# A change to a kernel

A Trainium2 kernel in raw Bass. Each change is traced through the code before it is run; then its result is given, and at the end why.

## The inputs

From the reference program:

~~~python
kernel_name = 'mk_cond_seq_d1_seqx_r2_49be34'
~~~

The reference program's inputs, by name, type and shape:

~~~text
x: float32 [2, 2048, 512]
cond_1024: float32 [2, 512]
L0_cond_norm_g: float32 [512]
L0_cond_norm_b: float32 [512]
L0_cond_Wq: float32 [512, 512]
L0_cond_bq: float32 [512]
L0_cond_Wk: float32 [512, 512]
L0_cond_bk: float32 [512]
L0_cond_Wv: float32 [512, 512]
L0_cond_bv: float32 [512]
L0_cond_emb_W: float32 [512, 1024]
L0_cond_emb_b: float32 [1024]
L0_cond_sn_g: float32 [512]
L0_cond_sn_b: float32 [512]
L0_cond_out_W: float32 [512, 512]
L0_cond_out_b: float32 [512]
~~~

## The kernel

This version passes the check below. Parts that the changes do not touch are left out, as marked.

~~~python
import math
from contextlib import ExitStack
import concourse.bass as bass
from concourse import mybir
F32 = mybir.dt.float32
F16 = mybir.dt.float16
I32 = mybir.dt.int32
ALU = mybir.AluOpType
ACT = mybir.ActivationFunctionType
AX = mybir.AxisListType
P = 128
HEADS = 16
EPS = 1e-5
Z_SCALE = 256.0
EK_SHIFT = 15 * math.log(2.0)
TOP = 8192.0
# ... lines 17 to 21 left out
def linear_attention_block(nc, x, cond, norm_g, norm_b, Wq, bq, Wk, bk, Wv, bv, emb_W, emb_b,
                           sn_g, sn_b, out_W, out_b, out):
    B, T, D = x.shape
    C = D // P
# ... lines 26 to 35 stand in the diff
        return w.rearrange("(j p) n -> p j n", p=P)
    def rows(v):
        return v.rearrange("(j p) -> j p", p=P)
    with ExitStack() as ctx:
        def sb(name, shape, dt=F32):
            return ctx.enter_context(nc.sbuf_tensor(name, shape, dt))
        def sem(name):
            return ctx.enter_context(nc.semaphore(name))
        wk = sb("wk", [P, 2, C, D], F16)
        wq = sb("wq", [P, 2, C, D], F16)
        wo = sb("wo", [P, 2, C, D], F16)
        wv = sb("wv", [P, C, D])
        NB = 3 + 4 * B
        wide = sb("wide", [P, NB, D])
        kb_row, qb_row, vb_row = wide[:, 0, :], wide[:, 1, :], wide[:, 2, :]
        def batch_row(kind, b):
            return wide[:, 3 + 4 * b + kind, :]
        MUL, ADD, GOB, GATE = range(4)
        ident = sb("ident", [P, P])
        ident16 = sb("ident16", [P, P], F16)
        ones = sb("ones", [P, P])
        z256 = sb("z256", [P, 1])
        cols = sb("cols", [P, NR])
# ... lines 59 to 74 stand in the diff
        zh = sb("zh", [P, 2 * NP, D], F16)
        zl = sb("zl", [P, 2 * NP, D], F16)
        zT = sb("zT", [P, 2 * NP, 2, C, P], F16)
        k_all = sb("k_all", [P, NP, 2, D])
        x_in = sb("x_in", [P, 4, 2, D])
        z_sb = sb("z_sb", [P, 2, 2, D])
# ... lines 81 to 104 left out
        spot = sb("spot", [P, 2, 1])
# ... lines 106 to 108 left out
        spare = k_all[:, :, :, :].rearrange("p i u c -> p (i u c)")
        PAIR = 2 * D
        t_sb = spare[:, 0:PAIR].rearrange("p (u c) -> p u c", u=2)
# ... lines 112 to 138 stand in the diff
            return isinstance(g, int) and g < n
        def ahead(i, g, u, n):
# ... lines 141 to 143 left out
        def over_tiles(eng, b, peel, step):
# ... lines 145 to 148 left out
            with eng.Fori(peel, NP - 3) as i:
                for u in range(2):
                    step(i, i + first, u)
        def over_pairs(eng, b, peel, end, step):
# ... lines 153 to 155 left out
                step(i, first + i)
            with eng.Fori(peeled, end) as i:
# ... lines 158 to 185 stand in the diff
                    sp.wait_ge(S["z_ready"], 2 * g - 6)
                sp.dma_start(x_in[:, g % 4, :, :], x_v[g]).then_inc(S["x_in_done"], 16)
            def load_residual(g):
                if not starts(g, 1):
                    sp.wait_ge(S["xr_in"], 16 * g)
                sp.dma_start(xr[:, g % 4, :, :], x_v[g]).then_inc(S["xr_in"], 16)
            def store(g):
                if not starts(g, 1):
                    sp.wait_ge(S["stored"], 16 * g)
                sp.wait_ge(S["out_ready"], 2 * g + 2)
                sp.dma_start(out_v[g], fo[:, g % 2, :, :]).then_inc(S["stored"], 16)
            for b in range(B):
                first = b * NP
                for i in range(4, NP):
                    load_x(first + i)
# ... lines 201 to 206 stand in the diff
                def step(i, g):
                    store(g)
                    load_residual(g + 4)
                if b + 1 < B:
                    sp.wait_ge(S["g_pair"], first + NP)
                    load_x(first + NP + 2)
                    load_x(first + NP + 3)
                over_pairs(sp, b, 1, NP - 4, step)
                for i in range(NP - 4, NP):
                    store(first + i)
            sp.wait_ge(S["stored"], 16 * B * NP)
        @block.gpsimd
        def _(pool):
# ... lines 220 to 222 left out
            pool.affine_select(out=ident[:, :], in_=ident[:, :], compare_op=ALU.not_equal, fill=1.0, base=0,
                               pattern=[[-1, P]], channel_multiplier=1).then_inc(S["const_ready"], 1)
            pool.wait_ge(S["const_ready"], 3)
            pool.tensor_copy(ident16[:, :], ident[:, :]).then_inc(S["const_ready"], 1)
            def low_z(g, i):
                pool.wait_ge(S["zh_ready"], g + 1)
                pool.tensor_tensor(zl[:, bass.ts(i, 2), :], z_sb[:, g % 2, :, :], zh[:, bass.ts(i, 2), :],
                                   ALU.subtract).then_inc(S["zl_ready"], 1)
            def sub_max(g, i):
                if not starts(g, 2):
                    pool.wait_ge(S["s_done"], g - 1)
                    pool.wait_ge(S["ekl_ready"], g - 1)
# ... lines 235 to 240 stand in the diff
                m = q_max[:, g % 2, u, :].rearrange("p (h o) -> p h o", o=1)
                pool.tensor_tensor(q, q, m.broadcast_to([P, HEADS, DH]), ALU.subtract).then_inc(S["qsub_done"], 1)
            def modulate(g, u, b):
                pool.wait_ge(S["n_ready"], 2 * g + u + 1)
                y = y_sb[:, g % 2, u, :]
                pool.tensor_tensor(y, y, batch_row(MUL, b), ALU.mult).then_inc(S["mul_ready"], 1)
            def residual(g, u, b):
                pool.wait_ge(S["xr_in"], 16 * g + 16)
                r = xr[:, g % 4, u, :]
                pool.tensor_tensor(r, r, batch_row(GOB, b), ALU.add).then_inc(S["xg_ready"], 1)
# ... lines 251 to 259 left out
            for b in range(B):
# ... lines 261 to 267 left out
                with pool.Fori(2, NP) as i:
                    low_z(i + first, i)
                pool.wait_ge(S["kT_done"], b + 1)
                pool.memset(acc[:, :, :], 0.0).then_inc(S["acc_cleared"], 1)
                pool.wait_ge(S["mrow_ready"], b + 1)
                if b > 0:
                    pool.wait_ge(S["ctx_done"], b)
                if b == 0:
                    pool.wait_ge(S["emb_done"], 1)
                sub_max(first, 0)
                sub_max(first + 1, 1)
# ... lines 279 to 286 stand in the diff
                for u in range(4):
                    sub_q_max(first + u // 2, u % 2)
                if b == 0:
                    pool.wait_ge(S["wide_in"], 16)
# ... lines 291 to 303 left out
                for i in range(NP - 3, NP + 1):
                    step(i, first + i, 0)
# ... lines 306 to 313 stand in the diff
                    act.wait_ge(S["stored"], 16 * g - 16)
                act.activation(fo[:, g % 2, u, :], ps[:, OUT_BANK, :], ACT.Identity,
                               scale=inv_o[:, b:b + 1]).then_inc(S["fin_ready"], 1)
            def normalise_z(g):
                act.wait_ge(S["stat_ready_z"], g + 1)
                if not starts(g, 2):
                    act.wait_ge(S["zl_ready"], g - 1)
                for u in range(2):
                    act.activation(z_sb[:, g % 2, u, :], x_in[:, g % 4, u, :], ACT.Identity,
                                   bias=z_nmr[:, g % 2, u:u + 1],
                                   scale=root[:, g % 2, u:u + 1]).then_inc(S["z_ready"], 1)
# ... lines 325 to 327 left out
            def keep_zT(g, i, u):
                if u == 0:
                    act.wait_ge(S["t_done"], 2 * g + 2)
                act.activation(zT[:, 2 * i + u, :, :, :].rearrange("p s j c -> p (s j c)"), ps16[:, Q_BANK + u, :],
                               ACT.Copy).then_inc(S["zT_ready"], 1)
# ... lines 333 to 350 left out
            def normalise_y(g, u):
                act.wait_ge(S["ystat_ready"], 2 * g + u + 1)
                y = y_sb[:, g % 2, u, :]
                act.activation(y, y, ACT.Identity, bias=y_nmr[:, g % 2, u:u + 1],
                               scale=y_root[:, g % 2, u:u + 1]).then_inc(S["n_ready"], 1)
            def tanh_h(g, u):
                act.wait_ge(S["cols_ready"], 1)
                act.wait_ge(S["h_ready"], 2 * g + u + 1)
                act.activation(t_sb[:, u, :], y_sb[:, g % 2, u, :], ACT.Tanh, scale=0.5).then_inc(S["tanh_ready"], 1)
            def high_s(g, u, b):
                act.wait_ge(S["sT_done"], 2 * g + u + 1)
                if not starts(g, 1):
# ... lines 363 to 380 stand in the diff
                    normalise_z(g + 2)
                    high_z(g + 2, i + 2)
                    for u in range(2):
                        keep_zT(g + 1, i + 1, u)
                over_pairs(act, b, 1, NP - 2, step_a)
# ... lines 386 to 404 stand in the diff
                act.activation(gT[:, 0:2, :], ps[:, G_BANK:G_BANK + 2, :], ACT.Copy).then_inc(S["gT_ready"], 1)
                def step(i, g, u):
# ... lines 407 to 431 left out
        def _(dve):
# ... lines 433 to 473 left out
            def front(g):
                for u in range(2):
                    stats_x(g, u)
                aggregate_x(g)
                halve_x(g)
                guess_x(g)
                for n in range(3):
                    square_x(g, n)
                    root_x(g, n)
                finish_x(g)
# ... lines 484 to 492 left out
                dve.tensor_tensor(acc[:, u, :], acc[:, u, :], k_all[:, i, u, :], ALU.max).then_inc(S["kmax_done"], 1)
# ... lines 494 to 502 left out
            def keep_q(g, u):
                dve.wait_ge(S["q_done"], 2 * g + u + 1)
                if not starts(g, 2):
                    dve.wait_ge(S["eqT_done"], 2 * g + u - 3)
                dve.scalar_tensor_tensor(out=q_sb[:, g % 2, u, :], in0=ps[:, Q_BANK + u, :], scalar=inv_q[:, 0:1],
                                         in1=qb_row, op0=ALU.mult, op1=ALU.add).then_inc(S["q_evac"], 1)
            def max_q(g, u):
                dve.wait_ge(S["q_evac"], 2 * g + u + 1)
                dve.tensor_reduce(q_max[:, g % 2, u, :], q_sb[:, g % 2, u, :].rearrange("p (h d) -> p h d", d=DH),
                                  AX.X, ALU.max).then_inc(S["qmax_done"], 1)
# ... lines 513 to 557 left out
                dve.tensor_tensor(y, y, batch_row(ADD, b), ALU.add).then_inc(S["h_ready"], 1)
# ... lines 559 to 563 left out
            def low_s(g, u, b):
                dve.wait_ge(S["sh_ready"], 2 * g + u + 1)
                dve.scalar_tensor_tensor(out=sT[:, 1, u, :, :].rearrange("p j c -> p (j c)"), in0=ps[:, ST_BANK, :],
                                         scalar=top_r[:, 3 + b:4 + b],
                                         in1=sT[:, 0, u, :, :].rearrange("p j c -> p (j c)"), op0=ALU.mult,
                                         op1=ALU.subtract).then_inc(S["sl_ready"], 1)
            done = [0]
            def link(ins):
                done[0] += 1
                ins.then_inc(S["setup_step"], 1)
                dve.wait_ge(S["setup_step"], done[0])
# ... lines 575 to 662 stand in the diff
                    dve.wait_ge(S["stored"], 16 * first)
                dve.wait_ge(S["acc_cleared"], 2 * b + 1)
# ... lines 665 to 686 left out
                step_a(NP - 4, first + NP - 4, False)
                for i in range(NP - 3, NP):
# ... lines 689 to 695 stand in the diff
                dve.wait_ge(S["ctx_step"], 6 * b + 1)
                dve.tensor_tensor(m_diag[:, :, :], ident[:, :].rearrange("p (o c) -> p o c", o=1).broadcast_to([P, C, P]),
                                  m_col[:, :].rearrange("p (j o) -> p j o", o=1).broadcast_to([P, C, P]),
# ... lines 699 to 720 stand in the diff
                dve.reciprocal(r_s[:, :], ps[:, CTX_BANK + 1, 0:C]).then_inc(S["ctx_step"], 1)
                dve.wait_ge(S["ctx_step"], 6 * b + 2)
                dve.wait_ge(S["ctx_done"], b + 1)
                for r in range(HC):
                    q = slice(r * DH, (r + 1) * DH)
                    last = dve.tensor_tensor(
                        ctx_bd[q, :, r, 0:DH], ps[q, CTX_BANK, :].rearrange("p (j c) -> p j c", j=C)[:, :, q],
                        r_s[q, :].rearrange("p (j o) -> p j o", o=1).broadcast_to([DH, C, DH]), ALU.mult)
                    last.then_inc(S["ctx_step"], 1)
                dve.wait_ge(S["ctx_step"], 6 * b + 6)
                for r in range(HC):
                    q = slice(r * DH, (r + 1) * DH)
                    last = dve.tensor_tensor(
# ... lines 734 to 788 left out
        def _(pe):
            def three(out_ap, high, low, w, ready=None):
                n = 0
                for s, part in ((0, high), (1, high), (0, low)):
                    for j in range(C):
                        last = pe.matmul(out_ap, part(j), w[:, s, j, :], start=(n == 0), stop=(n == 3 * C - 1))
                        n += 1
                last.then_inc(ready, 1)
            def turn_z(g, i):
                pe.wait_ge(S["zl_ready"], g + 1)
                for u in range(2):
                    for s, z in enumerate((zh, zl)):
                        for j in range(C):
                            last = pe.transpose(ps16[:, Q_BANK + u, (s * C + j) * P:(s * C + j + 1) * P],
                                                z[:, 2 * i + u, j * P:(j + 1) * P], ident16[:, :])
                    last.then_inc(S["t_done"], 1)
            def product_k(g, i, u):
# ... lines 806 to 808 left out
                bank = K_BANK + 2 * (g % 2) + u
                three(ps[:, bank, :], lambda j: zT[:, 2 * i + u, 0, j, :], lambda j: zT[:, 2 * i + u, 1, j, :], wk,
                      S["k_done"])
            def product_q(g, i, u):
                if not starts(g, 1):
                    pe.wait_ge(S["q_evac"], 2 * g + u - 1)
                three(ps[:, Q_BANK + u, :], lambda j: zT[:, 2 * i + u, 0, j, :], lambda j: zT[:, 2 * i + u, 1, j, :],
                      wq, S["q_done"])
            def product_g(g, i, start, stop):
                pe.wait_ge(S["ekl_ready"], g + 1)
                for u in range(2):
                    for c in range(C):
                        for n, (z, e) in enumerate(((zh, ekh), (zh, ekl), (zl, ekh))):
                            last = pe.matmul(ps[:, G_BANK + c, :], z[:, 2 * i + u, c * P:(c + 1) * P],
                                             e[:, g % 2, u, :], start=start and u == 0 and n == 0,
                                             stop=stop and u == 1 and n == 2)
                last.then_inc(S["g_pair"], 1)
                return last
            def turn_q(g, a, u):
# ... lines 828 to 830 left out
                for j in range(C):
                    last = pe.transpose(ps[:, EQT_BANK + u, j * P:(j + 1) * P], q_sb[:, a, u, j * P:(j + 1) * P],
                                        ident[:, :])
                last.then_inc(S["eqT_done"], 1)
            def product_y(g, u):
# ... lines 836 to 838 left out
                for j in range(C):
                    last = pe.matmul(ps[:, Y_BANK + j // 2, (j % 2) * YW:(j % 2 + 1) * YW], eqT[:, u, j, :],
                                     ctx_bd[:, j, :, :].rearrange("p h d -> p (h d)"), start=True, stop=True)
                last.then_inc(S["y_done"], 1)
            def turn_s(g, a, u):
                pe.wait_ge(S["s_ready"], 2 * g + u + 1)
                if not (starts(g, 1) and u == 0):
                    pe.wait_ge(S["sl_ready"], 2 * g + u)
                for j in range(C):
                    last = pe.transpose(ps[:, ST_BANK, j * P:(j + 1) * P], y_sb[:, a, u, j * P:(j + 1) * P],
                                        ident[:, :])
                last.then_inc(S["sT_done"], 1)
            def product_out(g, u):
                pe.wait_ge(S["sl_ready"], 2 * g + u + 1)
# ... lines 853 to 890 stand in the diff
                def step_a(i, g, more=True):
                    product_k(g, i, 0)
                    if more:
                        pe.wait_ge(S["zT_ready"], 2 * g + 2)
                        turn_z(g + 1, i + 1)
# ... lines 896 to 921 stand in the diff
                    for u in range(2):
# ... lines 923 to 935 stand in the diff
                product_y(first, 0)
                turn_q(first + 1, 1, 0)
# ... lines 938 to 944 stand in the diff
                    a3 = (a + (u + 3) // 2) % 2
# ... lines 946 to 948 left out
                    if lives(i5):
                        product_q(g5, i5, u5)
# ... lines 951 to 970 left out
def kernel(**inputs):
# ... lines 972 to 980 left out
    shape = arrays["in_x_dram"].shape
# ... lines 982 to 985 left out
~~~

## The check

Each version is built for the chip and then run in the instruction-level simulator with its race detector on. The run must end, and the outputs must be finite and agree with the reference within bounds. A version can fail by a data race, a semaphore race, a deadlock, NaN or inf, wrong values, a read of memory that it has not written, or a refusal by the build. The simulator fills memory that was never written with NaN and refuses most reads of bytes that still belong to an earlier tile.

## Change 1, to the kernel above

~~~diff
--- before.py
+++ after.py
@@ -26,10 +26,8 @@
     DH = D // HEADS
     HC = P // DH
     NP = T // (2 * P)
-    EC = emb_W.shape[1] // P
     YW = HC * (DH + 1)
-    VR = 8 * C
-    NR = VR + EC + B * C
+    NR = (2 + B) * C
     x_v = x.rearrange("b (i p u) c -> (b i) p u c", p=P, u=2)
     out_v = out.rearrange("b (i p u) c -> (b i) p u c", p=P, u=2)
     def chunked(w):
@@ -59,16 +57,13 @@
         prm = sb("prm", [NR, P])
         silu2 = sb("silu2", [P, B * C])
         silu_t = sb("silu_t", [P, B * C])
-        emb_c = sb("emb_c", [P, EC, B])
-        final_c = sb("final_c", [P, NB, C])
-        final_r = sb("final_r", [NB * C, P])
-        stat = sb("stat", [P, 3 + B])
-        stat_m = sb("stat_m", [3, 1])
-        stat_d = sb("stat_d", [3, 3])
+        size_c = sb("size_c", [P, C])
+        stat = sb("stat", [P, 3])
+        stat_m = sb("stat_m", [1, 1])
+        norm_top = sb("norm_top", [P, 2, C])
         pow2 = sb("pow2", [P, 3 + B])
         top_r = sb("top_r", [P, 3 + B])
-        bound = sb("bound", [P, B, 2])
-        bound_m = sb("bound_m", [B, 1])
+        bound = sb("bound", [B, 2])
         bound_d = sb("bound_d", [B, B])
         inv_k, inv_q = sb("inv_k", [P, 1]), sb("inv_q", [P, 1])
         inv_o = sb("inv_o", [P, B])
@@ -112,27 +107,25 @@
         sT = spare[:, PAIR:2 * PAIR].bitcast(F16).rearrange("p (s u j c) -> p s u j c", s=2, u=2, j=C)
         fo = spare[:, 2 * PAIR:4 * PAIR].rearrange("p (a u c) -> p a u c", a=2, u=2)
         xr = spare[:, 4 * PAIR:8 * PAIR].rearrange("p (a u c) -> p a u c", a=4, u=2)
-        wk_raw, wq_raw, wo_raw = (
-            spare[:, n * C * D:(n + 1) * C * D].rearrange("p (j n) -> p j n", j=C) for n in range(3))
-        zT_words = zT[:, :, :, :, :].rearrange("p t s j c -> p (t s j c)").bitcast(F32)
-        wk_g, wq_g = (zT_words[:, n * C * D:(n + 1) * C * D].rearrange("p (j n) -> p j n", j=C) for n in (2, 3))
+        wk_raw, wo_raw = (spare[:, n * C * D:(n + 1) * C * D].rearrange("p (j n) -> p j n", j=C) for n in range(2))
+        wq_raw = wk_raw
+        SNG, SNB, OUTB, COND, EMBB, EMB = 3, 4, 5, 6, 7, 9
         emb_a = ek[:, :, :, :].rearrange("p a u c -> p (a u) c").rearrange("p (j h) c -> p j (h c)", h=2)
         emb_b2 = q_sb[:, :, :, :].rearrange("p a u c -> p (a u) c").rearrange("p (j h) c -> p j (h c)", h=2)
-        scratch = nc.dram_tensor("rows_scratch", [NB * C, P], F32, kind="Internal").ap()
+        scratch = nc.dram_tensor("rows_scratch", [B, 4 * D], F32, kind="Internal").ap()
         ps = ctx.enter_context(nc.psum_tensor("ps", [P, 8, D], F32))
         ps16 = ps[:, :, :].bitcast(F16)
         Q_BANK, K_BANK, EQT_BANK, Y_BANK, OUT_BANK, ST_BANK = 0, 2, 2, 4, 6, 7
         G_BANK, M_BANK, CTX_BANK = 2, 6, 6
-        names = """prm_in x_in_done wk_in wq_in wv_in wo_in emb_in const_ready prm_T cols_ready silu_ready silu2_ready
-            emb_done fin_done rowsT rows_copied scr_out wide_in stat_ready statT stat_max_done stat_b
-            wk_scaled wq_scaled wk_hi wq_hi wo_hi wk_ready wq_ready wo_ready wv_ready bound_ready boundT
-            bound_diag bound_b scales_ready setup_step fin_step
-            x_stats x_step stat_ready_z z_ready zh_ready zl_ready t_done zT_ready k_done k_ready kmax_done
-            kT_done mdiag_ready mrow_done mrow_ready acc_cleared
+        names = """prm_in bias_in rows_in x_in_done wk_in wq_in wv_in wo_in emb_in const_ready prm_T cols_ready
+            silu_ready silu2_ready emb_done emb_kept rows_ready scr_out wide_in stat_ready statT stat_max_done
+            stat_b bias_done bias_ready wk_hi w_scaled w_high wk_ready w_ready wv_ready bound_diag bound_b
+            scales_ready setup_step x_stats x_step stat_ready_z z_ready zh_ready zl_ready t_done zT_ready
+            k_done k_ready kmax_done kT_done mdiag_ready mrow_done mrow_ready acc_cleared
             ksub_done exp_done ekh_ready ekl_ready s_done g_pair s_sum gT_ready ctx_done ctx_step ctx_ready
-            q_done q_evac qmax_done qsub_done qexp_done eqT_done eqT_ready y_done y_ready y_stats y_step ystat_ready gated
-            n_ready mul_ready h_ready tanh_ready s_ready sT_done sh_ready sl_ready o_done fin_ready
-            xr_in xg_ready out_ready stored rq_step""".split()
+            q_done q_evac qmax_done qsub_done qexp_done eqT_done eqT_ready y_done y_ready y_stats y_step
+            ystat_ready gated n_ready mul_ready h_ready tanh_ready s_ready sT_done sh_ready sl_ready o_done
+            fin_ready xr_in xg_ready out_ready stored rq_step""".split()
         S = {n: sem(n) for n in names}
         block = ctx.enter_context(nc.Block())
         def starts(g, n):
@@ -158,28 +151,14 @@
                 step(i, i + first)
         @block.sync
         def _(sp):
-            for n, v in enumerate([norm_g, norm_b, bq, bk, bv, sn_g, sn_b, out_b]):
-                sp.dma_start(prm[n * C:(n + 1) * C, :], rows(v)).then_inc(S["prm_in"], 16)
-            sp.dma_start(prm[VR:VR + EC, :], rows(emb_b)).then_inc(S["prm_in"], 16)
-            sp.dma_start(prm[VR + EC:NR, :], cond.rearrange("b (j p) -> (b j) p", p=P)).then_inc(S["prm_in"], 16)
+            sp.dma_start(x_in[:, 0, :, :], x_v[0]).then_inc(S["x_in_done"], 16)
             sp.dma_start(wk_raw, chunked(Wk)).then_inc(S["wk_in"], 16)
-            sp.dma_start(x_in[:, 0, :, :], x_v[0]).then_inc(S["x_in_done"], 16)
-            sp.dma_start(wq_raw, chunked(Wq)).then_inc(S["wq_in"], 16)
-            sp.dma_start(wo_raw, chunked(out_W)).then_inc(S["wo_in"], 16)
-            sp.wait_ge(S["x_in_done"], 16)
-            sp.dma_start(x_in[:, 1, :, :], x_v[1]).then_inc(S["x_in_done"], 16)
-            for n in range(2, 4):
+            for n in range(1, 4):
                 sp.wait_ge(S["x_in_done"], 16 * n)
                 sp.dma_start(x_in[:, n, :, :], x_v[n]).then_inc(S["x_in_done"], 16)
-            sp.dma_start(wv[:, :, :], chunked(Wv)).then_inc(S["wv_in"], 16)
             sp.dma_start(emb_a, chunked(emb_W)[:, 0:2, :]).then_inc(S["emb_in"], 16)
             sp.dma_start(emb_b2, chunked(emb_W)[:, 2:4, :]).then_inc(S["emb_in"], 16)
-            sp.wait_ge(S["rows_copied"], 1)
-            sp.dma_start(scratch, final_r[:, :]).then_inc(S["scr_out"], 16)
-            sp.wait_ge(S["scr_out"], 16)
-            sp.dma_start(wide[:, :, :].rearrange("p n c -> p (n c)"),
-                         scratch.rearrange("(o r) c -> o (r c)", o=1).broadcast_to([P, NB * D])
-                         ).then_inc(S["wide_in"], 16)
+            sp.dma_start(wv[:, :, :], chunked(Wv)).then_inc(S["wv_in"], 16)
             def load_x(g):
                 sp.wait_ge(S["x_in_done"], 16 * g)
                 if not starts(g, 4):
@@ -201,6 +180,17 @@
                 if b + 1 < B:
                     load_x(first + NP)
                     load_x(first + NP + 1)
+                if b == 0:
+                    sp.wait_ge(S["ksub_done"], 2)
+                    sp.dma_start(wq_raw, chunked(Wq)).then_inc(S["wq_in"], 16)
+                    sp.wait_ge(S["ksub_done"], 4)
+                    sp.dma_start(wo_raw, chunked(out_W)).then_inc(S["wo_in"], 16)
+                    sp.wait_ge(S["rows_ready"], 1)
+                    sp.dma_start(scratch.rearrange("b (r n) -> b r n", n=D), wide[0:B, 3:7, :]).then_inc(S["scr_out"], 16)
+                    sp.wait_ge(S["scr_out"], 16)
+                    sp.dma_start(wide[:, 3:NB, :].rearrange("p n c -> p (n c)"),
+                                 scratch.rearrange("b r -> (b r)").rearrange("(o r) -> o r", o=1)
+                                 .broadcast_to([P, 4 * B * D])).then_inc(S["wide_in"], 16)
                 sp.wait_ge(S["ksub_done"], first + NP)
                 for i in range(4):
                     load_residual(first + i)
@@ -235,6 +225,9 @@
                 pool.tensor_tensor(ek[:, g % 2, :, :], k_all[:, i, :, :],
                                    m_row.rearrange("p (o c) -> p o c", o=1).broadcast_to([P, 2, D]),
                                    ALU.subtract).then_inc(S["ksub_done"], 1)
+            def split_low(w, raw, n):
+                pool.wait_ge(S["w_high"], n)
+                pool.tensor_tensor(w[:, 1, :, :], raw, w[:, 0, :, :], ALU.subtract).then_inc(S["w_ready"], 1)
             def sub_q_max(g, u):
                 pool.wait_ge(S["qmax_done"], 2 * g + u + 1)
                 q = q_sb[:, g % 2, u, :].rearrange("p (h d) -> p h d", d=DH)
@@ -279,8 +272,12 @@
                 if b + 1 < B:
                     for i in range(2, NP):
                         sub_max(first + i, i)
-                        if i in (4, 6):
+                        if i in (5, 7):
                             low_z(first + NP + i // 2 - 2, i // 2 - 2)
+                        if i == 6:
+                            split_low(wq, wq_raw, 1)
+                if b == 0:
+                    split_low(wo, wo_raw, 2)
                 else:
                     with pool.Fori(2, NP) as i:
                         sub_max(i + first, i)
@@ -306,8 +303,19 @@
                     step(i, first + i, 1)
         @block.scalar
         def _(act):
+            for n, v in enumerate((norm_g, norm_b)):
+                act.dma_start(prm[n * C:(n + 1) * C, :], rows(v)).then_inc(S["prm_in"], 16)
+            act.dma_start(prm[2 * C:NR, :], cond.rearrange("b (j p) -> (b j) p", p=P)).then_inc(S["prm_in"], 16)
+            for n, v in enumerate((bk, bq, bv)):
+                act.dma_start(wide[0:1, n, :], v.rearrange("(o c) -> o c", o=1)).then_inc(S["bias_in"], 16)
+            for n, v in ((SNG, sn_g), (SNB, sn_b), (OUTB, out_b)):
+                act.dma_start(wide[0:B, n, :], v.rearrange("(o c) -> o c", o=1).broadcast_to([B, D])
+                              ).then_inc(S["rows_in"], 16)
+            act.dma_start(wide[0:B, EMBB:EMBB + 2, :].rearrange("b n c -> b (n c)"),
+                          emb_b.rearrange("(o c) -> o c", o=1).broadcast_to([B, 2 * D])).then_inc(S["rows_in"], 16)
+            act.dma_start(wide[0:B, COND, :], cond).then_inc(S["rows_in"], 16)
             act.wait_ge(S["cols_ready"], 1)
-            act.activation(silu_t[:, :], cols[:, VR + EC:NR], ACT.Tanh, scale=0.5).then_inc(S["silu_ready"], 1)
+            act.activation(silu_t[:, :], cols[:, 2 * C:NR], ACT.Tanh, scale=0.5).then_inc(S["silu_ready"], 1)
             def keep_out(g, u, b):
                 act.wait_ge(S["o_done"], 2 * g + u + 1)
                 if u == 0 and not starts(g, 2):
@@ -363,18 +371,31 @@
                     act.wait_ge(S["o_done"], 2 * g + u - 1)
                 act.activation(sT[:, 0, u, :, :].rearrange("p j c -> p (j c)"), ps[:, ST_BANK, :], ACT.Identity,
                                scale=top_r[:, 3 + b:4 + b]).then_inc(S["sh_ready"], 1)
-            def split_high(w, raw, n, ready):
-                act.activation(w[:, 0, :, :], raw, ACT.Identity, scale=top_r[:, n:n + 1]).then_inc(ready, 1)
+            def keep_row(n, bank):
+                act.wait_ge(S["bias_done"], n + 1)
+                act.activation(wide[:, n, :], ps[:, bank, :], ACT.Copy).then_inc(S["bias_ready"], 1)
+            def scale_split_high(w, raw, n):
+                act.wait_ge(S["scales_ready"], n + 1)
+                if n == 1:
+                    act.wait_ge(S["bias_done"], 3)
+                    for j in range(C):
+                        act.activation(raw[:, j, :], raw[:, j, :], ACT.Identity,
+                                       scale=norm_top[:, 1, j:j + 1]).then_inc(S["w_scaled"], 1)
+                else:
+                    act.activation(raw, raw, ACT.Identity, scale=top_r[:, 2:3]).then_inc(S["w_scaled"], 1)
+                act.wait_ge(S["w_scaled"], C * min(n, 1) + (n - 1))
+                act.activation(w[:, 0, :, :], raw, ACT.Copy).then_inc(S["w_high"], 1)
             normalise_z(0)
             high_z(0, 0)
             act.wait_ge(S["scales_ready"], 1)
-            split_high(wk, wk_g, 0, S["wk_hi"])
-            split_high(wq, wq_g, 1, S["wq_hi"])
-            split_high(wo, wo_raw, 2, S["wo_hi"])
+            for j in range(C):
+                act.activation(wk[:, 0, j, :], wk_raw[:, j, :], ACT.Identity,
+                               scale=norm_top[:, 0, j:j + 1]).then_inc(S["wk_hi"], 1)
+            keep_row(0, 6)
+            keep_zT(0, 0, 0)
+            keep_zT(0, 0, 1)
             normalise_z(1)
             high_z(1, 1)
-            keep_zT(0, 0, 0)
-            keep_zT(0, 0, 1)
             for b in range(B):
                 first = b * NP
                 def step_a(i, g):
@@ -386,19 +407,34 @@
                 for i in range(NP - 1, NP):
                     for u in range(2):
                         keep_zT(first + i, i, u)
+                if b == 0:
+                    act.wait_ge(S["emb_done"], 1)
+                    act.activation(wide[0:B, EMB:EMB + 2, :], ps[0:B, K_BANK:K_BANK + 2, :], ACT.Copy,
+                                   scale=0.5).then_inc(S["emb_kept"], 1)
+                    act.wait_ge(S["bias_done"], 2)
+                    act.activation(wide[:, 2, :], ps[:, K_BANK + 2, :], ACT.Copy).then_inc(S["bias_ready"], 1)
+                    for j in range(C):
+                        act.activation(wv[:, j, :], wv[:, j, :], ACT.Identity,
+                                       scale=cols[:, j:j + 1]).then_inc(S["wv_ready"], 1)
                 exp_k(first)
                 exp_k(first + 1)
                 if b + 1 < B:
                     for i in range(2, NP):
                         exp_k(first + i)
-                        if i in (3, 5):
-                            n = i // 2 - 1
+                        if i == 5:
+                            scale_split_high(wq, wq_raw, 1)
+                        if i in (4, 6):
+                            n = i // 2 - 2
                             normalise_z(first + NP + n)
                             act.wait_ge(S["g_pair"], first + n + 1)
                             high_z(first + NP + n, n)
                 else:
                     with act.Fori(2, NP) as i:
                         exp_k(i + first)
+                if b == 0:
+                    act.wait_ge(S["bias_done"], 3)
+                    act.activation(wide[:, 1, :], ps[:, 6, :], ACT.Copy).then_inc(S["bias_ready"], 1)
+                    scale_split_high(wo, wo_raw, 2)
                 for u in range(4):
                     exp_q(first + u // 2, u % 2)
                 act.wait_ge(S["g_pair"], first + NP)
@@ -575,88 +611,75 @@
             dve.wait_ge(S["prm_T"], 1)
             dve.tensor_copy(cols[:, :], ps[:, 7, 0:NR]).then_inc(S["cols_ready"], 1)
             dve.wait_ge(S["cols_ready"], 1)
-            dve.wait_ge(S["wk_in"], 16)
-            for j in range(C):
-                last = dve.tensor_scalar(wk_g[:, j, :], wk_raw[:, j, :], cols[:, j:j + 1], None, ALU.mult)
-            link(last)
-            dve.tensor_reduce(stat[:, 0:1], wk_g, AX.XY, ALU.max, apply_absolute_value=True)
-            dve.wait_ge(S["wq_in"], 16)
-            for j in range(C):
-                last = dve.tensor_scalar(wq_g[:, j, :], wq_raw[:, j, :], cols[:, j:j + 1], None, ALU.mult)
-            link(last)
-            dve.tensor_reduce(stat[:, 1:2], wq_g, AX.XY, ALU.max, apply_absolute_value=True)
-            dve.wait_ge(S["wo_in"], 16)
-            dve.tensor_reduce(stat[:, 2:3], wo_raw, AX.XY, ALU.max, apply_absolute_value=True).then_inc(S["stat_ready"], 1)
-            def spread_max(n, turned, m, d, ready):
-                link(dve.tensor_reduce(m[:, :], turned, AX.X, ALU.max))
-                dve.tensor_scalar(d[:, :], ident[0:n, 0:n], m[:, 0:1], None, ALU.mult).then_inc(ready, 1)
+            dve.wait_ge(S["silu_ready"], 1)
+            dve.scalar_tensor_tensor(out=silu2[:, :], in0=silu_t[:, :], scalar=1.0, in1=cols[:, 2 * C:NR],
+                                     op0=ALU.add, op1=ALU.mult).then_inc(S["silu2_ready"], 1)
+            front(0)
+            def size_weight(n, raw, came, scaled):
+                dve.wait_ge(came, 16)
+                link(dve.tensor_reduce(size_c[:, :], raw, AX.X, ALU.max, apply_absolute_value=True))
+                if scaled:
+                    link(dve.tensor_tensor(size_c[:, :], size_c[:, :], cols[:, 0:C], ALU.mult))
+                dve.tensor_reduce(stat[:, n:n + 1], size_c[:, :], AX.X, ALU.max,
+                                  apply_absolute_value=True).then_inc(S["stat_ready"], 1)
+            def size_all(n):
+                dve.wait_ge(S["statT"], n + 1)
+                dve.tensor_reduce(stat_m[:, :], ps[0:1, 7, 0:P], AX.X, ALU.max).then_inc(S["stat_max_done"], 1)
             def to_power(src, a, z):
                 link(dve.tensor_scalar(pow2[:, a:z], src, 1e-30, None, ALU.max))
                 link(dve.tensor_scalar(pow2[:, a:z].bitcast(I32), pow2[:, a:z].bitcast(I32), EXPONENT, None,
                                        ALU.bitwise_and))
                 link(dve.reciprocal(top_r[:, a:z], pow2[:, a:z]))
                 link(dve.tensor_scalar(top_r[:, a:z], top_r[:, a:z], TOP, None, ALU.mult))
-            dve.wait_ge(S["statT"], 1)
-            spread_max(3, ps[0:3, 6, 0:P], stat_m, stat_d, S["stat_max_done"])
-            dve.wait_ge(S["stat_b"], 1)
-            to_power(ps[:, 6, 0:3], 0, 3)
-            dve.tensor_scalar(inv_k[:, :], pow2[:, 0:1], 1.0 / (TOP * Z_SCALE), None, ALU.mult)
-            dve.tensor_scalar(inv_q[:, :], pow2[:, 1:2], 1.0 / (TOP * Z_SCALE), None, ALU.mult).then_inc(S["scales_ready"], 1)
-            def split_low(w, raw, n, high, ready):
-                dve.wait_ge(high, 1)
-                dve.scalar_tensor_tensor(out=w[:, 1, :, :], in0=raw, scalar=top_r[:, n:n + 1], in1=w[:, 0, :, :],
-                                         op0=ALU.mult, op1=ALU.subtract).then_inc(ready, 1)
-            front(0)
-            split_low(wk, wk_g, 0, S["wk_hi"], S["wk_ready"])
+            def scale_weight(n, inv):
+                dve.wait_ge(S["stat_b"], n + 1)
+                to_power(ps[:, 7, P:P + 1], n, n + 1)
+                if inv is not None:
+                    link(dve.tensor_scalar(norm_top[:, n, :], cols[:, 0:C], top_r[:, n:n + 1], None, ALU.mult))
+                    link(dve.tensor_scalar(inv[:, :], pow2[:, n:n + 1], 1.0 / (TOP * Z_SCALE), None, ALU.mult))
+                dve.memset(spot[:, 0, 0:1], 0.0).then_inc(S["scales_ready"], 1)
+            size_weight(0, wk_raw, S["wk_in"], True)
+            size_all(0)
+            scale_weight(0, inv_k)
+            for j in range(C):
+                dve.wait_ge(S["wk_hi"], j + 1)
+                last = dve.scalar_tensor_tensor(out=wk[:, 1, j, :], in0=wk_raw[:, j, :],
+                                                scalar=norm_top[:, 0, j:j + 1], in1=wk[:, 0, j, :], op0=ALU.mult,
+                                                op1=ALU.subtract)
+            last.then_inc(S["wk_ready"], 1)
             front(1)
-            split_low(wq, wq_g, 1, S["wq_hi"], S["wq_ready"])
-            split_low(wo, wo_raw, 2, S["wo_hi"], S["wo_ready"])
             front(2)
-            dve.wait_ge(S["silu_ready"], 1)
-            dve.scalar_tensor_tensor(out=silu2[:, :], in0=silu_t[:, :], scalar=1.0, in1=cols[:, VR + EC:NR],
-                                     op0=ALU.add, op1=ALU.mult).then_inc(S["silu2_ready"], 1)
-            dve.wait_ge(S["emb_done"], 1)
-            for j in range(C):
-                last = dve.tensor_scalar(wv[:, j, :], wv[:, j, :], cols[:, j:j + 1], None, ALU.mult)
-            last.then_inc(S["wv_ready"], 1)
-            pc = ps[:, 7, :]
-            link(dve.scalar_tensor_tensor(out=emb_c[:, :, :], in0=pc[:, 0:EC * B].rearrange("p (o b) -> p o b", b=B),
-                                     scalar=0.5, in1=cols[:, VR:VR + EC].rearrange("p (o b) -> p o b", b=1)
-                                     .broadcast_to([P, EC, B]), op0=ALU.mult, op1=ALU.add))
-            for n, r in enumerate((3, 2, 4)):
-                link(dve.tensor_tensor(final_c[:, n, :], pc[:, EC * B + n * C:EC * B + (n + 1) * C],
-                                       cols[:, r * C:(r + 1) * C], ALU.add))
-            sng, snb, ob = cols[:, 5 * C:6 * C], cols[:, 6 * C:7 * C], cols[:, 7 * C:8 * C]
-            for b in range(B):
-                scale, shift = emb_c[:, 0:C, b], emb_c[:, C:2 * C, b]
-                gate = cols[:, VR + EC + b * C:VR + EC + (b + 1) * C]
-                f = 3 + 4 * b
-                link(dve.scalar_tensor_tensor(out=final_c[:, f + MUL, :], in0=scale, scalar=1.0, in1=sng,
-                                              op0=ALU.add, op1=ALU.mult))
-                link(dve.scalar_tensor_tensor(out=final_c[:, f + ADD, :], in0=scale, scalar=1.0, in1=snb,
-                                              op0=ALU.add, op1=ALU.mult))
-                link(dve.tensor_tensor(final_c[:, f + ADD, :], final_c[:, f + ADD, :], shift, ALU.add))
-                link(dve.tensor_tensor(final_c[:, f + GOB, :], gate, ob, ALU.mult))
-                link(dve.tensor_copy(final_c[:, f + GATE, :], gate))
-                link(dve.tensor_reduce(bound[:, b, :], final_c[:, f:f + 2, :], AX.X, ALU.max,
-                                       apply_absolute_value=True))
-                dve.scalar_tensor_tensor(out=stat[:, 3 + b:4 + b], in0=bound[:, b, 0:1], scalar=math.sqrt(D) * 1.01,
-                                         in1=bound[:, b, 1:2], op0=ALU.mult, op1=ALU.add).then_inc(S["bound_ready"], 1)
-            dve.wait_ge(S["rowsT"], 1)
-            dve.tensor_copy(final_r[:, :], ps[0:NB * C, 7, 0:P]).then_inc(S["rows_copied"], 1)
-            dve.wait_ge(S["boundT"], 1)
-            spread_max(B, ps[0:B, 6, 0:P], bound_m, bound_d, S["bound_diag"])
-            dve.wait_ge(S["bound_b"], 1)
-            to_power(ps[:, 6, 0:B], 3, 3 + B)
-            for b in range(B):
-                link(dve.scalar_tensor_tensor(out=inv_o[:, b:b + 1], in0=pow2[:, 3 + b:4 + b], scalar=0.5 / TOP ** 2,
-                                              in1=pow2[:, 2:3], op0=ALU.mult, op1=ALU.mult))
             link(dve.memset(ctx_bd[:, :, :, :], 0.0))
             for r in range(HC):
                 last = dve.memset(ctx_bd[r * DH:(r + 1) * DH, :, r, DH:DH + 1], 1.0)
             link(last)
             link(dve.memset(z256[:, :], Z_SCALE))
-            dve.wait_ge(S["wide_in"], 16)
+            dve.wait_ge(S["bias_ready"], 1)
+            def modulation_rows():
+                rw = lambda n: wide[0:B, n, :]
+                dve.wait_ge(S["rows_in"], 80)
+                dve.wait_ge(S["emb_kept"], 1)
+                link(dve.tensor_tensor(wide[0:B, EMB:EMB + 2, :], wide[0:B, EMB:EMB + 2, :],
+                                       wide[0:B, EMBB:EMBB + 2, :], ALU.add))
+                for n in (SNG, SNB):
+                    link(dve.scalar_tensor_tensor(out=rw(n), in0=rw(EMB), scalar=1.0, in1=rw(n), op0=ALU.add,
+                                                  op1=ALU.mult))
+                link(dve.tensor_tensor(rw(SNB), rw(SNB), rw(EMB + 1), ALU.add))
+                link(dve.tensor_tensor(rw(OUTB), rw(OUTB), rw(COND), ALU.mult))
+                dve.memset(spot[:, 1, 0:1], 0.0).then_inc(S["rows_ready"], 1)
+                link(dve.tensor_reduce(bound[:, :], wide[0:B, SNG:SNB + 1, :], AX.X, ALU.max,
+                                       apply_absolute_value=True))
+                link(dve.scalar_tensor_tensor(out=bound[:, 0:1], in0=bound[:, 0:1], scalar=math.sqrt(D) * 1.01,
+                                              in1=bound[:, 1:2], op0=ALU.mult, op1=ALU.add))
+                dve.tensor_scalar(bound_d[:, :], ident[0:B, 0:B], bound[:, 0:1], None,
+                                  ALU.mult).then_inc(S["bound_diag"], 1)
+            def scale_silu():
+                dve.wait_ge(S["bound_b"], 1)
+                to_power(ps[:, 7, P:P + B], 3, 3 + B)
+                for b in range(B):
+                    link(dve.scalar_tensor_tensor(out=inv_o[:, b:b + 1], in0=pow2[:, 3 + b:4 + b],
+                                                  scalar=0.5 / TOP ** 2, in1=pow2[:, 2:3], op0=ALU.mult,
+                                                  op1=ALU.mult))
             for b in range(B):
                 first = b * NP
                 if b > 0:
@@ -689,7 +712,6 @@
                     for u in range(2):
                         keep_k(first + i, i, u)
                         running_max(first + i, i, u)
-                keep_q(first, 0)
                 dve.wait_ge(S["kT_done"], b + 1)
                 dve.tensor_reduce(m_col[:, :], ps[:, M_BANK:M_BANK + 2, :].rearrange("p u (j t) -> p j u t", j=C),
                                   AX.XY, ALU.max).then_inc(S["ctx_step"], 1)
@@ -699,22 +721,35 @@
                                   ALU.mult).then_inc(S["mdiag_ready"], 1)
                 dve.wait_ge(S["mrow_done"], b + 1)
                 dve.tensor_scalar(m_row, ps[:, M_BANK, :], EK_SHIFT, None, ALU.subtract).then_inc(S["mrow_ready"], 1)
-                keep_q(first, 1)
-                keep_q(first + 1, 0)
-                keep_q(first + 1, 1)
-                for u in range(4):
-                    max_q(first + u // 2, u % 2)
                 dve.wait_ge(S["acc_cleared"], 2 * b + 2)
                 split_ek(first)
                 split_ek(first + 1)
                 if b + 1 < B:
                     for i in range(2, NP):
                         split_ek(first + i)
-                        if i in (2, 4):
+                        if i in (3, 5):
                             front(first + NP + i // 2 - 1)
+                        if i == 2:
+                            size_weight(1, wq_raw, S["wq_in"], True)
+                        elif i == 3:
+                            size_all(1)
+                        elif i == 4:
+                            scale_weight(1, inv_q)
+                            size_weight(2, wo_raw, S["wo_in"], False)
+                        elif i == 5:
+                            size_all(2)
+                        elif i == 6:
+                            scale_weight(2, None)
+                            modulation_rows()
+                    scale_silu()
                 else:
                     with dve.Fori(2, NP) as i:
                         split_ek(i + first)
+                if b == 0:
+                    dve.wait_ge(S["bias_ready"], 3)
+                for u in range(4):
+                    keep_q(first + u // 2, u % 2)
+                    max_q(first + u // 2, u % 2)
                 dve.wait_ge(S["g_pair"], first + NP)
                 dve.tensor_copy(gT[:, 2:4, :], ps[:, G_BANK + 2:G_BANK + 4, :]).then_inc(S["gT_ready"], 1)
                 dve.wait_ge(S["s_sum"], b + 1)
@@ -853,38 +888,28 @@
                 if not (starts(g, 1) and u == 0):
                     pe.wait_ge(S["fin_ready"], 2 * g + u)
                 three(ps[:, OUT_BANK, :], lambda j: sT[:, 0, u, j, :], lambda j: sT[:, 1, u, j, :], wo, S["o_done"])
+            def turn_size(n):
+                pe.wait_ge(S["stat_ready"], n + 1)
+                pe.transpose(ps[0:1, 7, 0:P], stat[:, n:n + 1], ident[:, :]).then_inc(S["statT"], 1)
+            def spread_size(n):
+                pe.wait_ge(S["stat_max_done"], n + 1)
+                pe.matmul(ps[:, 7, P:P + 1], ones[0:1, :], stat_m[:, :], start=True, stop=True).then_inc(S["stat_b"], 1)
+            def bias_product(n, w, bank):
+                for j in range(C):
+                    pe.matmul(ps[:, bank, :], cols[:, C + j:C + j + 1].broadcast_to([P, P]), w[:, j, :],
+                              start=(j == 0), stop=False)
+                pe.matmul(ps[:, bank, :], ones[0:1, :], wide[0:1, n, :], start=False,
+                          stop=True).then_inc(S["bias_done"], 1)
             pe.wait_ge(S["const_ready"], 4)
-            pe.wait_ge(S["prm_in"], 160)
+            pe.wait_ge(S["prm_in"], 48)
             pe.transpose(ps[:, 7, 0:NR], prm[:, :], ident[0:NR, 0:NR]).then_inc(S["prm_T"], 1)
-            pe.wait_ge(S["stat_ready"], 1)
-            pe.transpose(ps[0:3, 6, 0:P], stat[:, 0:3], ident[:, :]).then_inc(S["statT"], 1)
-            pe.wait_ge(S["stat_max_done"], 1)
-            pe.matmul(ps[:, 6, 0:3], ones[0:3, :], stat_d[:, :], start=True, stop=True).then_inc(S["stat_b"], 1)
             pe.wait_ge(S["cols_ready"], 1)
-            pe.wait_ge(S["silu2_ready"], 1)
-            pe.wait_ge(S["emb_in"], 32)
-            for o in range(EC):
-                for j in range(C):
-                    e = emb_a if j < 2 else emb_b2
-                    pe.matmul(ps[:, 7, o * B:(o + 1) * B], e[:, j % 2, o * P:(o + 1) * P], silu2[:, j:B * C:C],
-                              start=(j == 0), stop=(j == C - 1))
+            turn_z(0, 0)
             pe.wait_ge(S["wk_in"], 16)
-            pe.wait_ge(S["wq_in"], 16)
-            pe.wait_ge(S["wv_in"], 16)
-            for n, w in enumerate((wk_raw, wq_raw, wv)):
-                for o in range(C):
-                    at = EC * B + n * C + o
-                    for j in range(C):
-                        last = pe.matmul(ps[:, 7, at:at + 1], w[:, j, o * P:(o + 1) * P],
-                                         cols[:, C + j:C + j + 1], start=(j == 0), stop=(j == C - 1))
-            last.then_inc(S["emb_done"], 1)
-            pe.wait_ge(S["bound_ready"], B)
-            pe.transpose(ps[0:NB * C, 7, 0:P], final_c[:, :, :].rearrange("p n j -> p (n j)"),
-                         ident[:, :]).then_inc(S["rowsT"], 1)
-            pe.transpose(ps[0:B, 6, 0:P], stat[:, 3:3 + B], ident[:, :]).then_inc(S["boundT"], 1)
-            pe.wait_ge(S["bound_diag"], 1)
-            pe.matmul(ps[:, 6, 0:B], ones[0:B, :], bound_d[:, :], start=True, stop=True).then_inc(S["bound_b"], 1)
-            turn_z(0, 0)
+            pe.wait_ge(S["bias_in"], 48)
+            turn_size(0)
+            spread_size(0)
+            bias_product(0, wk_raw, 6)
             pe.wait_ge(S["wk_ready"], 1)
             for b in range(B):
                 first = b * NP
@@ -896,26 +921,58 @@
                     product_k(g, i, 1)
                 over_pairs(pe, b, 2, NP - 1, step_a)
                 step_a(NP - 1, first + NP - 1, False)
-                if b == 0:
-                    pe.wait_ge(S["wq_ready"], 1)
                 pe.wait_ge(S["zT_ready"], 2 * (first + NP))
-                product_q(first, 0, 0)
+                if b == 0:
+                    pe.wait_ge(S["silu2_ready"], 1)
+                    pe.wait_ge(S["emb_in"], 32)
+                    pe.wait_ge(S["k_ready"], 2 * NP - 2)
+                    for h in range(2):
+                        for j in range(C):
+                            e = emb_a if j < 2 else emb_b2
+                            last = pe.matmul(ps[0:B, K_BANK + h, :], silu2[:, j:B * C:C],
+                                             e[:, j % 2, h * D:(h + 1) * D], start=(j == 0), stop=(j == C - 1))
+                    last.then_inc(S["emb_done"], 1)
+                else:
+                    product_q(first, 0, 0)
                 pe.wait_ge(S["kmax_done"], 2 * (first + NP))
                 for u in range(2):
                     for j in range(C):
                         last = pe.transpose(ps[:, M_BANK + u, j * P:(j + 1) * P], acc[:, u, j * P:(j + 1) * P],
                                             ident[:, :])
                 last.then_inc(S["kT_done"], 1)
-                product_q(first, 0, 1)
+                if b > 0:
+                    product_q(first, 0, 1)
                 pe.wait_ge(S["mdiag_ready"], b + 1)
                 pe.matmul(ps[:, M_BANK, :], ones[:, :], m_diag[:, :, :].rearrange("p j c -> p (j c)"), start=True,
                           stop=True).then_inc(S["mrow_done"], 1)
-                product_q(first + 1, 1, 0)
-                product_q(first + 1, 1, 1)
+                if b == 0:
+                    pe.wait_ge(S["wv_in"], 16)
+                    pe.wait_ge(S["k_ready"], 2 * NP)
+                    bias_product(2, wv, K_BANK + 2)
                 pe.wait_ge(S["k_ready"], 2 * (first + NP))
+                if b == 0:
+                    pe.wait_ge(S["bias_ready"], 2)
+                    pe.wait_ge(S["emb_kept"], 1)
                 product_g(first, 0, True, False)
-                with pe.Fori(1, NP - 1) as i:
-                    product_g(i + first, i, False, False)
+                if b == 0:
+                    for i in range(1, NP - 1):
+                        product_g(i, i, False, False)
+                        if i == 2:
+                            turn_size(1)
+                        elif i == 3:
+                            spread_size(1)
+                            bias_product(1, wq_raw, 6)
+                        elif i == 4:
+                            turn_size(2)
+                        elif i == 5:
+                            spread_size(2)
+                        elif i == 6:
+                            pe.wait_ge(S["bound_diag"], 1)
+                            pe.matmul(ps[:, 7, P:P + B], ones[0:B, :], bound_d[:, :], start=True,
+                                      stop=True).then_inc(S["bound_b"], 1)
+                else:
+                    with pe.Fori(1, NP - 1) as i:
+                        product_g(i + first, i, False, False)
                 product_g(first + NP - 1, NP - 1, False, True)
                 pe.wait_ge(S["s_done"], first + NP)
                 for j in range(C):
@@ -923,13 +980,19 @@
                         last = pe.matmul(ps[:, CTX_BANK + 1, j:j + 1], acc[:, u, j * P:(j + 1) * P], z256[:, :],
                                          start=(u == 0), stop=(u == 1))
                 last.then_inc(S["s_sum"], 1)
-                product_q(first + 2, 2, 0)
+                if b == 0:
+                    pe.wait_ge(S["w_ready"], 1)
+                    product_q(first, 0, 0)
+                    product_q(first, 0, 1)
+                product_q(first + 1, 1, 0)
+                product_q(first + 1, 1, 1)
                 pe.wait_ge(S["gT_ready"], 2 * b + 2)
                 for j in range(C):
                     for c in range(C):
                         last = pe.matmul(ps[:, CTX_BANK, j * P:(j + 1) * P], gT[:, c, j * P:(j + 1) * P],
                                          wv[:, c, j * P:(j + 1) * P], start=(c == 0), stop=(c == C - 1))
                 last.then_inc(S["ctx_done"], 1)
+                product_q(first + 2, 2, 0)
                 turn_q(first, 0, 0)
                 turn_q(first, 0, 1)
                 pe.wait_ge(S["ctx_ready"], HC * (b + 1))
@@ -938,7 +1001,7 @@
                 product_y(first, 1)
                 product_y(first + 1, 0)
                 if b == 0:
-                    pe.wait_ge(S["wo_ready"], 1)
+                    pe.wait_ge(S["w_ready"], 2)
                 def step_c(i, g, a, u):
                     i3, g3, u3 = ahead(i, g, u, 3)
                     i5, g5, u5 = ahead(i, g, u, 5)
~~~

### Trace

1. The diff, hunk by hunk.
- Sizes: `NR = (2 + B) * C`.
- Buffers: `emb_c`, `final_c`, `final_r` and `stat_d` go; `size_c`, `norm_top` and `bound [B, 2]` come. `wq_raw = wk_raw`, scratch becomes `[B, 4*D]`, and semaphores are renamed.
- SP: it loads wk, x and emb first. It reloads `wq_raw` and `wo_raw` after `ksub_done`, then sends `wide[0:B, 3:7]` through scratch into `wide[:, 3:NB]`.
- Pool: `split_low`, and moved `low_z`.
- ACT: DMAs of parameters, biases and rows; weight scaling; bias and embedding copies.
- DVE: `size_weight`, `size_all`, `scale_weight`, `modulation_rows`, `scale_silu`, and `keep_q` later.
- PE: `turn_size`, `spread_size` and `bias_product` on banks 7 and 6; emb on banks 2 and 3; `product_q` later for b = 0.

2. Sizes. `emb_a` holds two of four chunks, and `emb_b2` the others, so C = 4 and D = 512. The guards at i = 6 and 7 fit NP = 8 and B = 2. NR = 16 then. `prm_in` gets 3 DMAs = 48, `bias_in` 48, and `rows_in` 3 + 1 + 1 = 5, so 80. Each matches its wait. NB = 11, and rows EMB 9 and 10 fit.

3. Does the shared raw buffer clash? `wk_raw` is 2048 words, which is `k_all` pairs 0 and 1. The wk readers are DVE, ACT (`wk_hi`) and PE `bias_product(0, wk_raw, 6)`. `keep_k` writes after `k_done`, which a later matmul raises, and the Trainium skill's TensorE page has MATMULs completing in order. The wq load waits for `ksub_done` 2, when pairs 0 and 1 are read out. wo takes pairs 2 and 3, with `ksub_done` 4. Both are covered.

4. Are wq and wo rewritten too early? The ACT scaling of wq waits for `bias_done` 3, the third product (order 0, 2, 1), and `scales_ready` 2 follows the DVE sizing. `w_scaled` reaches 4 for wq, with wait 4*1+0 = 4; for wo it is 5, with wait 4+1 = 5. Pool waits for `w_high` 1 or 2. `t_sb` and `sT` reuse wq's bytes after `product_q`, which follows `pe.wait_ge(S["w_ready"], 1)`; `fo` follows `w_ready` 2. This closes.

5. PSUM banks 2 to 5 for b = 0. Emb writes banks 2 and 3 after `k_ready` 14, so pair 6 (banks 2 and 3) is out; pair 7 uses 4 and 5. `bias_product(2, wv, K_BANK + 2)` waits for `k_ready` 16. `product_g` starts after `bias_ready` 2 and `emb_kept` 1. Bank 6 is written by bias 1 after `stat_ready` 2, hence after the DVE read of `m_row`, and the ctx product waits for `gT_ready` 2, behind ACT's copy. No clash.

6. Could the interleaving deadlock? DVE i=2 needs `wq_in`, which needs only `ksub_done` 2. PE after `product_g(2)` turns size 1, DVE i=3 reduces it, PE i=3 spreads it and makes bias 1. DVE i=4 scales, ACT i=5 uses `scales_ready` 2, and Pool i=6 uses `w_high` 1. `front(8)` at DVE i=3 feeds ACT i=4, which feeds Pool's `low_z` at i=5; `front(9)` feeds i=6 and then 7. Size 2: DVE i=4, PE i=4, DVE i=5, PE i=5, DVE i=6. The bound: DVE i=6, PE i=6. Every wait points backwards.

7. Is the broadcast into `wide` ordered against all users of rows 3 to 10? DVE in `modulation_rows` finishes rows 3, 4 and 5, each through `link`, and then runs `dve.memset(spot[:, 1, 0:1], 0.0).then_inc(S["rows_ready"], 1)`. The finished rows are visible to SP. The next line is `link(dve.tensor_reduce(bound[:, :], wide[0:B, SNG:SNB + 1, :], ...))`, which reads rows 3 and 4 of partitions 0 and 1 after the signal.

8. SP's side: `sp.wait_ge(S["rows_ready"], 1)`, DMA from `wide[0:B, 3:7, :]` to scratch, `scr_out` 16, then a DMA writing `wide[:, 3:NB, :]`. That destination includes rows 3 and 4 on partitions 0 and 1. Does a wait hold this write behind the reduce? SP waits only for `scr_out`, raised by its own DMA; `bound_diag` and `setup_step` are not awaited there. The roughly 2 µs DMA round trip makes the overlap unlikely in time, but it is no ordering. The read and the write are unordered. For partition 0, row 3 the broadcast carries the same values, and row 4 too, yet it is still a conflicting pair.

9. Bank 7 at the end of the b = 0 loop. `scale_silu()` runs after `split_ek(7)` and reads `ps[:, 7, P:P + B]`. PE, after raising `bound_b`, runs `product_g(7)`, waits for `s_done` 8 and writes `ps[:, CTX_BANK + 1, j:j + 1]`, which is bank 7, columns 0 to 3, all quadrants. The line raising `s_done` is left out. The printed `ekl_ready` wait comes from before `scale_silu`, and no printed wait makes PE follow the DVE read. The columns differ, but the PSUM page states that a TensorE write and a VectorE read in one bank and quadrant collide whichever columns they use. This is a second suspicion.

10. Remaining reads. `keep_q` of `qb_row` has `bias_ready` 3. `kb_row` has `bias_ready` 1, through `keep_row(0, 6)`. The removed DVE wait on `wide_in` is covered for the ADD row, since it follows Pool's multiply, which follows `pool.wait_ge(S["wide_in"], 16)`. `ek` is overwritten by Pool only after `emb_done`. The scratch source DMA finishes before its bytes are overwritten, by `scr_out`. Operands are legal: Pool touches SBUF only, and the bias matmuls use fp32 on both sides.

11. Weighing. No deadlock or value fault was found; values would come out right, since the broadcast rewrites identical data on partition 0, while partition 1's rows change from batch 1's to batch 0's. These matter to the bound only if the reduce is late. The strongest finding is step 7 and 8: the DVE reduce over `wide` rows 3 and 4 after `rows_ready`, against SP's DMA write. It exists on every schedule as an unordered pair, with step 9 behind it. The forecast is a data race reported on `wide`.

Verdict before the run: it fails with a data race (chance of passing: 10 in 100).

### Result

The version failed with a data race.

~~~text
RaceCondition: Single-core race (core 0)
WRITE(wide) without proper synchronization with prior op READ(wide) which is DVE instruction #298, but this WRITE is only synchronized with DVE instructions through #297. The current op is SDMA packets on HWDGE queue of SP (qSPDynamicHW) engines 0,1,2,3,4,5,6,7,8,9,10,11,12,13,14,15 (#17 on engine 0).
Prior Instruction I-2523 : DVE TensorReduce out=[dt.float32@bound_set:[[2, 2], [1, 2]]] in=[dt.float32@wide_set+1536:[[5632, 2], [512, 2], [1, 512]]] op=AluOpType.max axis=AxisListType.X apply_absolute_value=True  update:S[setup_step]++1
Current Instruction I-88 :  SP DMACopy wait:S[scr_out]>=16 out=[dt.float32@wide_set+1536:[[5632, 128], [1, 4096]]] in=[dt.float32@rows_scratch_set:[[0, 128], [1, 4096]]] queue=qSPDynamicHW mode=Copy oob_is_err=True cce_op=AluOpType.bypass single_packet=False ant_dge_precooked=True  update:S[wide_in]+=16
~~~

## Trying a fix

Steps 7 and 8 found it: DVE #298 is the `TensorReduce` into `bound`, #297 the `memset` raising `rows_ready`, and the `scr_out`-gated broadcast is the write to `wide`. Signalling must follow the reduce. Step 9's bank 7 read has the same late-reader shape, so `scale_silu` moves too.

~~~diff
--- before.py
+++ after.py
@@ -667,7 +667,7 @@
                 link(dve.tensor_tensor(rw(SNB), rw(SNB), rw(EMB + 1), ALU.add))
                 link(dve.tensor_tensor(rw(OUTB), rw(OUTB), rw(COND), ALU.mult))
-                dve.memset(spot[:, 1, 0:1], 0.0).then_inc(S["rows_ready"], 1)
                 link(dve.tensor_reduce(bound[:, :], wide[0:B, SNG:SNB + 1, :], AX.X, ALU.max,
                                        apply_absolute_value=True))
+                dve.memset(spot[:, 1, 0:1], 0.0).then_inc(S["rows_ready"], 1)
                 link(dve.scalar_tensor_tensor(out=bound[:, 0:1], in0=bound[:, 0:1], scalar=math.sqrt(D) * 1.01,
                                               in1=bound[:, 1:2], op0=ALU.mult, op1=ALU.add))
@@ -742,5 +742,5 @@
                             scale_weight(2, None)
                             modulation_rows()
-                    scale_silu()
+                            scale_silu()
                 else:
                     with dve.Fori(2, NP) as i:
~~~

`link` makes DVE wait for the reduce before `rows_ready`, so the broadcast follows it. `scale_silu` now precedes `split_ek(7)`, and `product_g(7)` likely waits on that through `ekl_ready` 8. `bound_b` needs only `product_g(6)` and `bound_diag`, both reachable by then, so no cycle appears. The remaining risk is a second fault in the left-out lines or the reused buffers, hidden by the first; passing is more likely than not. Chance of passing: 77 in 100.

The patched version passed the check.

The run confirms that raising `rows_ready` after the awaited reduce cures the reported race; the patched version was not run on a chip. It gives up the overlap of the reduce with SP's copy to scratch; a second wait before the broadcast alone would keep it. Moving `scale_silu` makes DVE wait for `bound_b` before `split_ek(7)`. That hunk rests on a left-out line, likely the one raising `ekl_ready`, and no run tested it alone.

## Why change 1 failed

The deciding rule is that a semaphore orders only what precedes its increment; the order of DVE's lines in `modulation_rows` supplies the rest. In the kernel before the change the bounds were reduced from `final_c`, and `wide` was filled from scratch by a DMA alone.

On a chip nothing orders the two. The fixed DMA cost of about 2 µs, which the Trainium skill's DMA page gives, probably hides the overlap (not run). A late reduce would read batch 0's rows on partition 1 and could give batch 1 a wrong power-of-two scale, so harm is possible but unproven.

The trace in hindsight. Steps 7 and 8 decided it.

Step 1 is incomplete in "`bias_product` on banks 7 and 6": `turn_size` and `spread_size` use bank 7, but the `bias_product` calls use bank 6, then `K_BANK + 2` = 4, then 6.

Step 9 leaned on the unprinted line that raises `s_done`. No run shown reports that pair, but the patch moved `scale_silu` ahead of `split_ek(7)`, so the passing run neither proves nor refutes the doubt. It does bear out step 6's finding of no deadlock, for the patched version in the simulator.

To carry over. Before a DMA overwrites a buffer, check that the waits in front of it, directly or through a chain of other waits, cover the last read of those bytes and not merely their last write.
